# A change to a kernel

A Trainium2 kernel in raw Bass. Each change is traced through the code before it is run; then its result is given, and at the end why.

## The inputs

From the reference program:

~~~python
kernel_name = 'mk_sandwich_d1_jaxref_r8_9905da'
_drawn_inputs = setup_inputs
def setup_inputs(seed: int=0):
    np.random.seed(seed)
    _w = jnp.asarray
    def _L0_attn_setup():
        import jax, jax.numpy as jnp
        import numpy as np
        B, N, D = (8, 256, 128)
        key = jax.random.key(seed)
        k1, k2, k3, k4 = jax.random.split(key, 4)
        data = jax.random.normal(k1, (B, N, D), dtype=jnp.float32)
        W1 = jax.random.normal(k2, (1, D), dtype=jnp.float32) * 0.02
        b1 = jnp.zeros((D,), dtype=jnp.float32)
        W2 = jax.random.normal(k3, (2 * D, D), dtype=jnp.float32) * 0.02
        return {'data': data, 'W1': W1, 'b1': b1, 'W2': W2}
    _L0_attn_in = _L0_attn_setup()
    def _L0_ffn_setup():
        import jax, jax.numpy as jnp
        import numpy as np
        D_IN, D_HID = (128, 512)
        def _ternary(key, shape):
            return jax.random.randint(key, shape, -1, 2).astype(jnp.float32)
        def _tlin(x, w, s):
            return jnp.einsum('bsi,oi->bso', x, w) * s
        key = jax.random.key(seed)
        ks = jax.random.split(key, 12)
        inv = lambda fan: 1.0 / np.sqrt(fan).astype(np.float32)
        return {'x': jax.random.normal(ks[0], (4, 256, D_IN), dtype=jnp.float32), 'w1_w': _ternary(ks[1], (D_HID, D_IN)), 'w1_s': jax.random.uniform(ks[2], (D_HID,), dtype=jnp.float32) * inv(D_IN), 'w2_w': _ternary(ks[3], (D_HID, D_IN)), 'w2_s': jax.random.uniform(ks[4], (D_HID,), dtype=jnp.float32) * inv(D_IN), 'h1_w': _ternary(ks[5], (D_HID, D_HID)), 'h1_s': jax.random.uniform(ks[6], (D_HID,), dtype=jnp.float32) * inv(D_HID), 'h2_w': _ternary(ks[7], (D_HID, D_HID)), 'h2_s': jax.random.uniform(ks[8], (D_HID,), dtype=jnp.float32) * inv(D_HID), 'w3_w': _ternary(ks[9], (D_IN, D_HID)), 'w3_s': jax.random.uniform(ks[10], (D_IN,), dtype=jnp.float32) * inv(D_HID)}
    _L0_ffn_in = _L0_ffn_setup()
    _d = {'L0_attn_data': _L0_attn_in['data'], 'L0_attn_W1': _L0_attn_in['W1'], 'L0_attn_b1': _L0_attn_in['b1'], 'L0_attn_W2': _L0_attn_in['W2'], 'L0_ffn_w1_w': _L0_ffn_in['w1_w'], 'L0_ffn_w1_s': _L0_ffn_in['w1_s'], 'L0_ffn_w2_w': _L0_ffn_in['w2_w'], 'L0_ffn_w2_s': _L0_ffn_in['w2_s'], 'L0_ffn_h1_w': _L0_ffn_in['h1_w'], 'L0_ffn_h1_s': _L0_ffn_in['h1_s'], 'L0_ffn_h2_w': _L0_ffn_in['h2_w'], 'L0_ffn_h2_s': _L0_ffn_in['h2_s'], 'L0_ffn_w3_w': _L0_ffn_in['w3_w'], 'L0_ffn_w3_s': _L0_ffn_in['w3_s']}
    _x0 = _d['L0_attn_data']
    _d['L0_attn_data'] = jax.random.normal(jax.random.fold_in(jax.random.key(seed), 1), (2, 1024, 128), dtype=_x0.dtype)
    del _x0
    return _d
def setup_inputs(seed=0):
    import zlib
    import numpy as np
    out = dict(_drawn_inputs(seed))
    spreads = {'L0_attn_b1': (0.0, 0.269)}
    factors = {}
    for name, (base, spread) in spreads.items():
        noise = np.random.default_rng([zlib.crc32(name.encode()), seed]).standard_normal(out[name].shape)
        drawn = base * np.exp(spread * noise) if base else spread * noise
        out[name] = jnp.asarray(drawn.astype(out[name].dtype))
    for name, factor in factors.items():
        out[name] = (out[name] * factor).astype(out[name].dtype)
    return out
~~~

## The kernel

This version passes the check below. Parts that the changes do not touch are left out, as marked.

~~~python
from contextlib import ExitStack
import concourse.bass as bass
from concourse import mybir
ALU = mybir.AluOpType
ACT = mybir.ActivationFunctionType
AX = mybir.AxisListType
F32 = mybir.dt.float32
F16 = mybir.dt.float16
I32 = mybir.dt.int32
U16 = mybir.dt.uint16
P = 128
EPS = 1e-5
MIN_SQ = 1e-12
N_SCALE = 256.0
W_SCALE = 64.0
LO_SCALE = 2048.0
WARM_UP = 16
A_SCALE = 4096.0
GT = 4
GW = GT * P
def build(nc, data, identity, cols, attn_w, up_w, h1_w, h2_w, w3_w, s3_row, out):
    D = data.shape[1]
    HID = w3_w.shape[0]
    assert D == P
    M = HID // P
    G = data.shape[0] // GW
    BG = 2
    B = G // BG
    BT = BG * GT
    BW = BG * GW
    NR = BG * GT
    UP_TURNS = BG * M
    NS = 2 * HID // 512 + 2 * M + M * D // 512
    x_dram = data.rearrange("(g p t) d -> g p t d", p=P, t=GT)
    out_dram = out.rearrange("(g p t) d -> g p t d", p=P, t=GT)
    with ExitStack() as ctx:
        def sb(name, shape, dt=F32):
            return ctx.enter_context(nc.sbuf_tensor(name, shape, dt))
        def sem(name):
            return ctx.enter_context(nc.semaphore(name))
# ... lines 41 to 69 left out
        root3 = sb("root3", [P, GT // 2])
        gq = sb("gq", [P, G, GT])
        base = sb("base", [P, 3, G, GT])
        rstd = sb("rstd", [P, 3, G, GT])
# ... lines 74 to 82 left out
        z_pos = sb("z_pos", [P, 2, GW])
        sp = sb("sp", [P, 2, GW])
        sp_hi = sb("sp_hi", [P, 2, GW], F16)
        sp_lo = sb("sp_lo", [P, 2, GW], F16)
        y = sb("y", [P, 2, GT, D])
        y2 = sb("y2", [P, 2, GT, D])
        a_hi = sb("a_hi", [P, G, GW], F16)
        a_lo = sb("a_lo", [P, G, GW], F16)
        silu_f = sb("silu_f", [P, 4, GW])
        gelu_f = sb("gelu_f", [P, 4, GW])
        ho_hi = sb("ho_hi", [P, BG, M, GW], F16)
        ho_lo = sb("ho_lo", [P, BG, M, GW], F16)
        he_hi = sb("he_hi", [P, BG, M, GW], F16)
        he_lo = sb("he_lo", [P, BG, M, GW], F16)
        sink = sb("sink", [P, 2 * G * M + M])
        ps_row = ctx.enter_context(nc.psum_tensor("ps_row", [P, 2, 512], F32))
        ps_two = ctx.enter_context(nc.psum_tensor("ps_two", [P, 2, 512], F32))
        ps_up = ctx.enter_context(nc.psum_tensor("ps_up", [P, 4, 512], F32))
        x_in = [sem(f"x_in{g}") for g in range(G)]
        x0_rest_in = sem("x0_rest_in")
        ident_in, cols_in, aw_in, s3_in, up_in, h1_in, h2_in, w3_in = (
            sem(n) for n in ("ident_in", "cols_in", "aw_in", "s3_in", "up_in", "h1_in", "h2_in", "w3_in"))
        ones_set = sem("ones_set")
        warm_set = sem("warm_set")
        pool_step = sem("pool_step")
        vec_step = sem("vec_step")
        z_abs_ready = sem("z_abs_ready")
        z_exp_ready = sem("z_exp_ready")
        rstd_ready = [None] + [sem(f"rstd_ready{n}") for n in (1, 2, 3)]
        centred3 = sem("centred3")
        base_ready = [sem(f"base_ready{n}") for n in range(4)]
        root_ready = sem("root_ready")
        root3_ready = sem("root3_ready")
# ... lines 116 to 153 left out
        up_ready = sem("up_ready")
        silu_done = sem("silu_done")
        gate_done = sem("gate_done")
        up_hi_ready = sem("up_hi_ready")
        up_lo_ready = sem("up_lo_ready")
        hid_ready = sem("hid_ready")
        gelu_done = sem("gelu_done")
        hid_hi_ready = sem("hid_hi_ready")
        hid_lo_ready = sem("hid_lo_ready")
        down_ready = sem("down_ready")
        down_read = sem("down_read")
        half_ready = sem("half_ready")
        out_stored = sem("out_stored")
        off_up = 0
        off_hid = [2 * HID, 2 * HID + M * HID]
        off_w3 = 2 * HID + 2 * M * HID
        blocks = [(off_up, off_hid[0], up_in), (off_hid[0], off_hid[1], h1_in),
                  (off_hid[1], off_w3, h2_in), (off_w3, off_w3 + M * D, w3_in)]
        parts = [(c, min(1024, c1 - c)) for c0, c1, _ in blocks for c in range(c0, c1, 1024)]
        act_high = [(c, loaded) for c0, c1, loaded in blocks[:2] for c in range(c0, c1, 1024)]
        vec_high = [i for i, (c, _) in enumerate(parts) if c >= off_hid[1]]
        def scaled(c):
            return c - 2 * HID
        def half_cols(h):
            return slice(0, GW) if h is None else slice(h * GW // 2, (h + 1) * GW // 2)
        def tiles(h):
            return range(GT) if h is None else range(h * GT // 2, (h + 1) * GT // 2)
        turns = []
        last_downs = []
        for b in range(B):
            last = (b + 1) * BG - 1
            for layer in range(2):
                for g in range(b * BG, last + 1):
                    halves = (0, 1) if layer == 1 and g == G - 1 else (None,)
                    for h in halves:
                        for m in range(M):
                            if layer == 1 and g == last and m == 2:
                                if b == B - 1:
                                    last_downs.append(("down", last, 0) if h == 1 else ("down", last - 1, None))
                                else:
                                    turns.append(("down", last - 1, None))
                            turns.append(("hidden", layer, g, m, h))
            (turns if b < B - 1 else last_downs).append(("down", last, None if b < B - 1 else 1))
        hids = [turn[1:] for turn in turns if turn[0] == "hidden"]
        downs = [turn[1:] for turn in turns + last_downs if turn[0] == "down"]
        def hid_index(layer, g, m, h=None):
            return hids.index((layer, g, m, h))
        def down_bank(g, h=None):
            if g < G - BG:
                return ps_two[:, turns.index(("down", g, h)) % 2]
            return ps_row[:, last_downs.index(("down", g, h)) % 2]
        def turn_read(turn):
            kind, *what = turns[turn]
            if kind == "down":
                return down_read, downs.index(tuple(what)) + 1
            return gelu_done, hids.index(tuple(what)) + 1
        def gate_tile(n):
            return gate_f[:, n % 4]
        def row_bank(g):
            return ps_two[:, g] if g < BG else ps_row[:, g % BG]
        def row_tiles(g):
            return row_bank(g).rearrange("p (t d) -> p t d", t=GT)
        def n_bank(g):
            return ps_two[:, g % BG]
        def up_bank(m, j):
            return ps_up[:, 2 * ((m + 1) % 2) + j]
        block = ctx.enter_context(nc.Block())
        @block.sync
        def _(sync):
            sync.dma_start(x[:, 0, 0:GT // 2], x_dram[0][:, 0:GT // 2]).then_inc(x_in[0], 16)
            sync.dma_start(x[:, 1], x_dram[1]).then_inc(x_in[1], 16)
            sync.dma_start(ident[:], identity).then_inc(ident_in, 16)
            sync.dma_start(x[:, 2], x_dram[2]).then_inc(x_in[2], 16)
            sync.dma_start(x[:, 3], x_dram[3]).then_inc(x_in[3], 16)
            sync.dma_start(aw[:].rearrange("p (k n) -> p k n", k=2), attn_w).then_inc(aw_in, 16)
            sync.dma_start(col[:], cols).then_inc(cols_in, 16)
            sync.dma_start(wf[:, 0:off_hid[0]], up_w).then_inc(up_in, 16)
            for off, w, s in ((off_hid[0], h1_w, h1_in), (off_hid[1], h2_w, h2_in)):
                sync.dma_start(wf[:, off:off + M * HID].rearrange("p (k n) -> p k n", k=M),
                               w.rearrange("(k p) n -> p k n", p=P)).then_inc(s, 16)
            sync.dma_start(wf[:, off_w3:off_w3 + M * D].rearrange("p (k n) -> p k n", k=M),
                           w3_w.rearrange("(k p) n -> p k n", p=P)).then_inc(w3_in, 16)
            sync.dma_start(s3b[:], s3_row.partition_broadcast(P)).then_inc(s3_in, 16)
            for g in range(BG):
                sync.wait_ge(half_ready, 2 * (g + 1))
                sync.dma_start(out_dram[g], x1[:, g]).then_inc(out_stored, 16)
            for g in range(BG, G):
                for half in range(2):
                    sync.wait_ge(half_ready, 2 * g + half + 1)
                    t = slice(half * GT // 2, (half + 1) * GT // 2)
                    sync.dma_start(out_dram[g][:, t], x1[:, g, t]).then_inc(out_stored, 16)
            sync.wait_ge(out_stored, 16 * (BG + 2 * (G - BG)))
        @block.gpsimd
        def _(pool):
            steps = [0]
            def step(ins):
                steps[0] += 1
                ins.then_inc(pool_step, 1)
                return steps[0]
            def row_length(g):
                pool.wait_ge(pow0_ready, g + 1)
                s = step(nc.gpsimd.tensor_tensor(gq[:, g], pow0[:, g, 0:GT], pow0[:, g, GT:2 * GT], ALU.mult))
                pool.wait_ge(pool_step, s)
                nc.gpsimd.tensor_tensor(gq[:, g], gq[:, g], base0[:, g, 0:GT], ALU.mult).then_inc(gq_ready, 1)
            def rstd_pow(n, g, h=None):
                pool.wait_ge(base_ready[n], g + 1)
                t = slice(tiles(h)[0], tiles(h)[-1] + 1)
                nc.gpsimd.tensor_tensor(rstd[:, n - 1, g, t], base[:, n - 1, g, t], neg_half[:, t],
                                        ALU.pow).then_inc(rstd_ready[n], 1)
            def normalise(n, g, src, dst, r, ts, done):
                s = step(nc.gpsimd.tensor_scalar(neg_mean[:, n, g], mv[:, n, g, :, 0], -1.0, 0.0,
                                                 ALU.mult, ALU.add))
                pool.wait_ge(pool_step, s)
                for t in ts:
                    ins = nc.gpsimd.tensor_scalar(dst[:, t], src[:, t], neg_mean[:, n, g, t:t + 1], r[:, t:t + 1],
                                                  ALU.add, ALU.mult)
                ins.then_inc(done, 1)
            def n_rows(g):
                pool.wait_ge(pow0_ready, g + 1)
                normalise(0, g, x[:, g], nrm[:, g], pow0[:, g, 0:GT], range(GT), n_rows_pool)
            def shift(g):
                pool.wait_ge(base_ready[2], g + 1)
                s = step(nc.gpsimd.tensor_scalar(neg_mean[:, 2, g], mv[:, 2, g, :, 0], -1.0, 0.0,
                                                 ALU.mult, ALU.add))
                pool.wait_ge(rstd_ready[2], g + 1)
                pool.wait_ge(pool_step, s)
                nc.gpsimd.tensor_tensor(shift2[:, g], neg_mean[:, 2, g], rstd[:, 1, g],
                                        ALU.mult).then_inc(shift2_ready, 1)
            nc.gpsimd.memset(warm[:], 0.0).then_inc(warm_set, 1)
            nc.gpsimd.memset(ones[:], 1.0).then_inc(ones_set, 1)
            pool.wait_ge(pool_step, step(nc.gpsimd.memset(neg_half[:], -0.5)))
            n_rows(2)
            n_rows(3)
            row_length(0)
            row_length(1)
            row_length(2)
            row_length(3)
            rstd_pow(1, 0)
            rstd_pow(2, 0)
            rstd_pow(1, 1)
            rstd_pow(2, 1)
            rstd_pow(1, 2)
            rstd_pow(1, 3)
            rstd_pow(2, 2)
            shift(2)
            rstd_pow(2, 3)
            shift(3)
            rstd_pow(3, 0)
            rstd_pow(3, 1)
            rstd_pow(3, 2)
            rstd_pow(3, 3, 0)
        @block.scalar
        def _(act):
            def root(g):
                act.wait_ge(base_ready[0], g + 1)
                nc.scalar.activation(root0[:, g], base0[:, g], ACT.Sqrt).then_inc(root_ready, 1)
            def last_root(h):
                act.wait_ge(base_ready[3], G + h)
                t = slice(tiles(h)[0], tiles(h)[-1] + 1)
                nc.scalar.activation(root3[:], base[:, 2, G - 1, t], ACT.Sqrt).then_inc(root3_ready, 1)
            def n_rows(g, ts):
                act.wait_ge(shift0_ready, 1)
                for t in ts:
                    ins = nc.scalar.activation(nrm[:, g, t], x[:, g, t], ACT.Identity, bias=shift0[:, t:t + 1],
                                               scale=pow0[:, g, t:t + 1])
                ins.then_inc(n_rows_act, 1)
            def n_high(g):
                act.wait_ge(nT_ready, g + 1)
                nc.scalar.copy(n_hi[:, g * GW:(g + 1) * GW], n_bank(g)).then_inc(n_hi_ready, 1)
            def relu_sums(b, rs):
                for i in rs:
                    n = b * NR + i
                    act.wait_ge(sim_ready, n + 1)
                    if n >= 2:
                        act.wait_ge(relu_done, n - 1)
                    pair = ps_up[:, 2 * (n % 2):2 * (n % 2) + 2].rearrange("p a n -> p (a n)")
                    nc.scalar.activation(relu_sink[:, n % 2], pair, ACT.Relu,
                                         accum_out=rows[:, b, i:i + 1]).then_inc(relu_done, 1)
            def attn_weights_high():
                act.wait_ge(aw_c_ready, 1)
                nc.scalar.copy(aw_hi[:], aw_c[:]).then_inc(aw_hi_ready, 1)
            def weights_high(i):
                c, loaded = act_high[i]
                act.wait_ge(loaded, 16)
                nc.scalar.activation(w_hi[:, c:c + 1024], wf[:, c:c + 1024], ACT.Copy,
                                     scale=W_SCALE).then_inc(w_hi_act, 1)
            def weights_scaled(i):
                c, loaded = act_high[i]
                act.wait_ge(loaded, 16)
                nc.scalar.activation(w_his[:, scaled(c):scaled(c) + 1024], wf[:, c:c + 1024], ACT.Copy,
                                     scale=W_SCALE / LO_SCALE).then_inc(w_his_act, 1)
            def norm2(g):
                act.wait_ge(shift2_ready, g - BG + 1)
                for t in range(GT):
                    ins = nc.scalar.activation(nrm[:, g, t], x1[:, g, t], ACT.Identity, bias=shift2[:, g, t:t + 1],
                                               scale=rstd[:, 1, g, t:t + 1])
                ins.then_inc(norm2_act, 1)
            def z_size(g):
                act.wait_ge(count_ready, g + 1)
                act.wait_ge(colk_ready, 1)
                if g >= 2:
                    act.wait_ge(sp_ready, g - 1)
                w1c, b1c = colk[:, 4 * M:4 * M + 1], col[:, 4 * M + 1:4 * M + 2]
                nc.scalar.activation(z_abs[:, g % 2], ps_row[:, g % 2], ACT.Abs, bias=b1c,
                                     scale=w1c).then_inc(z_abs_ready, 1)
            def z_positive(g):
                act.wait_ge(z_abs_ready, g + 1)
                w1c, b1c = colk[:, 4 * M:4 * M + 1], col[:, 4 * M + 1:4 * M + 2]
                nc.scalar.activation(z_pos[:, g % 2], ps_row[:, g % 2], ACT.Relu, bias=b1c,
                                     scale=w1c).then_inc(z_read, 1)
            def softplus_exp(g):
                z = z_abs[:, g % 2]
                act.wait_ge(z_abs_ready, g + 1)
                nc.scalar.activation(z, z, ACT.Exp, scale=-1.0).then_inc(z_exp_ready, 1)
            def softplus_ln(g):
                z = z_abs[:, g % 2]
                act.wait_ge(z_exp_ready, g + 1)
                nc.scalar.activation(z, z, ACT.Ln, bias=1.0).then_inc(softplus_log, 1)
            def a_high(g):
                act.wait_ge(aT_ready, g + 1)
                nc.scalar.activation(a_hi[:, g], row_bank(g), ACT.Copy, scale=A_SCALE).then_inc(a_hi_ready, 1)
            def silu(g, ms):
                for m in ms:
# ... lines 377 to 380 left out
                    if g < BG:
                        nc.scalar.activation(silu_f[:, n % 4], up_bank(m, 0), ACT.Silu,
                                             scale=colk[:, m:m + 1]).then_inc(silu_done, 1)
                    else:
                        nc.scalar.activation(silu_f[:, n % 4], up_bank(m, 0), ACT.Tanh,
                                             scale=colk[:, 4 * M + 1 + m:4 * M + 2 + m]).then_inc(silu_done, 1)
            def up_hi(g, m):
                n = M * g + m
                act.wait_ge(gate_done, n + 1)
                if g >= BG:
                    act.wait_ge(down_ready, g - BG + 1)
                nc.scalar.activation(ho_hi[:, g % BG, m], gate_tile(n), ACT.Copy,
                                     scale=1.0 / LO_SCALE).then_inc(up_hi_ready, 1)
            def gelu(layer, g, ms=range(M), h=None):
                dst = (he_hi, ho_hi)[layer]
                scale = colk[:, (2 + layer) * M:(3 + layer) * M]
                for m in ms:
                    n = hid_index(layer, g, m, h)
                    src = ps_two[:, turns.index(("hidden", layer, g, m, h)) % 2, half_cols(h)]
                    act.wait_ge(hid_ready, n + 1)
                    nc.scalar.activation(dst[:, g % BG, m, half_cols(h)], src, ACT.Gelu,
                                         scale=scale[:, m:m + 1]).then_inc(hid_hi_ready, 1)
                    if n >= 4:
                        act.wait_ge(hid_lo_ready, n - 3)
                    nc.scalar.activation(gelu_f[:, n % 4, half_cols(h)], src, ACT.Gelu,
                                         scale=scale[:, m:m + 1]).then_inc(gelu_done, 1)
            nc.scalar.dma_start(x[:, 0, GT // 2:GT], x_dram[0][:, GT // 2:GT]).then_inc(x0_rest_in, 16)
            root(0)
            n_rows(0, [0, 1])
            root(1)
            n_rows(0, [2, 3])
# ... lines 412 to 520 left out
            gelu(1, 2, [3])
            gelu(1, 3, [0], 0)
            gelu(1, 3, [1], 0)
            gelu(1, 3, [2], 0)
            gelu(1, 3, [3], 0)
            gelu(1, 3, [0], 1)
            gelu(1, 3, [1], 1)
            gelu(1, 3, [2], 1)
            gelu(1, 3, [3], 1)
            last_root(1)
        @block.tensor
        def _(pe):
            def n_transpose(g):
                if g == 0:
                    pe.wait_ge(ident_in, 16)
                if g == 0:
                    pe.wait_ge(n_rows_act, 2)
                elif g < BG:
                    pe.wait_ge(n_rows_vec, g)
                else:
                    pe.wait_ge(n_rows_pool, g - 1)
                    pe.wait_ge(n_lo_ready, g - 1)
                for t in range(GT):
                    mm = nc.tensor.transpose(n_bank(g)[:, t * P:(t + 1) * P], nrm[:, g, t], ident[:])
                mm.then_inc(nT_ready, 1)
# ... lines 546 to 558 left out
            def similarity(b, rs):
                for i in rs:
                    sim_half(b, i, 0)
                    sim_half(b, i, 1)
            def counter(g):
# ... lines 564 to 573 left out
                mm.then_inc(count_ready, 1)
            def row_product(dst, hi, lo, w, first):
                for t in range(GT):
                    o = dst[:, t * P:(t + 1) * P]
# ... lines 578 to 584 left out
            def attn_data(g):
                if g == 0:
                    pe.wait_ge(aw_lo_ready, 1)
                pe.wait_ge(n_lo_ready, g + 1)
                if g < BG:
                    pe.wait_ge(n_lo_ready, g + 3)
                else:
                    pe.wait_ge(z_read, g + 1)
                c = slice(g * GW, (g + 1) * GW)
                row_product(row_bank(g), n_hi[:, c], n_lo[:, c], slice(0, D), True).then_inc(pa_ready, 1)
            def attn_counter(g):
                pe.wait_ge(sp_hi_ready, g + 1)
                pe.wait_ge(sp_lo_ready, g + 1)
                pe.wait_ge(data_scaled, g + 1)
                row_product(row_bank(g), sp_hi[:, g % 2], sp_lo[:, g % 2],
                            slice(D, 2 * D), False).then_inc(pb_ready, 1)
            def a_transpose(g):
                if g < BG:
                    pe.wait_ge(norm2_vec, g + 1)
                else:
                    pe.wait_ge(norm2_act, g - BG + 1)
                for t in range(GT):
                    mm = nc.tensor.transpose(row_bank(g)[:, t * P:(t + 1) * P], nrm[:, g, t], ident[:])
                mm.then_inc(aT_ready, 1)
            def product(dst, w_col, w_for_lo, hi, lo, first, last, general):
                w = slice(w_col, w_col + P)
                nc.tensor.matmul(dst, w_hi[:, w], hi, start=first, stop=False)
                if general:
                    nc.tensor.matmul(dst, w_lo[:, w], hi, start=False, stop=False)
                return nc.tensor.matmul(dst, w_for_lo, lo, start=False, stop=last)
            def low_parts(general, off):
                if general:
                    pe.wait_ge(w_lo_ready, sum(c < off for c, _ in parts))
            def up(g, general, ms=range(M)):
# ... lines 619 to 622 left out
                for m in ms:
# ... lines 624 to 628 left out
                    for j in range(2):
                        c = off_up + j * HID + m * P
                        product(up_bank(m, j), c, w_hi[:, c:c + P], a_hi[:, g], a_lo[:, g],
                                True, True, general).then_inc(up_ready, 1)
            def hidden(layer, g, general, ms=range(M), h=None):
                src_hi, src_lo = ((ho_hi, ho_lo), (he_hi, he_lo))[layer]
                low_parts(general, off_hid[layer] + M * HID)
                if layer == 0:
                    pe.wait_ge(w_hi_act, len(act_high))
                    pe.wait_ge(w_his_act, len(act_high) - 1)
                else:
                    pe.wait_ge(w_his_vec, len(vec_high) - 1)
                for m in ms:
                    turn = turns.index(("hidden", layer, g, m, h))
                    if turn >= 2:
                        pe.wait_ge(*turn_read(turn - 2))
                    else:
                        pe.wait_ge(a_lo_ready, turn + 1)
                    for k in range(M):
                        if m == 0 and layer == 0:
                            pe.wait_ge(up_hi_ready, M * g + k + 1)
                            pe.wait_ge(up_lo_ready, M * g + k + 1)
                        elif m == 0:
                            pe.wait_ge(hid_hi_ready, hid_index(0, g, k) + 1)
                            pe.wait_ge(hid_lo_ready, hid_index(0, g, k) + 1)
                        c = off_hid[layer] + k * HID + m * P
                        mm = product(ps_two[:, turn % 2, half_cols(h)], c, w_his[:, scaled(c):scaled(c) + P],
                                     src_hi[:, g % BG, k, half_cols(h)], src_lo[:, g % BG, k, half_cols(h)], k == 0,
                                     k == M - 1, general)
                    mm.then_inc(hid_ready, 1)
            def down(g, general, h=None):
                low_parts(general, off_w3 + M * D)
                pe.wait_ge(w_his_vec, len(vec_high))
                if g < G - BG:
                    pe.wait_ge(*turn_read(turns.index(("down", g, h)) - 2))
                elif last_downs.index(("down", g, h)) < 2:
                    pe.wait_ge(a_lo_ready, G)
                else:
                    pe.wait_ge(down_read, BG + last_downs.index(("down", g, h)) - 1)
                for k in range(M):
                    pe.wait_ge(hid_hi_ready, hid_index(1, g, k, h) + 1)
                    pe.wait_ge(hid_lo_ready, hid_index(1, g, k, h) + 1)
                    w = slice(off_w3 + k * D, off_w3 + (k + 1) * D)
                    ws = slice(scaled(w.start), scaled(w.stop))
                    for t in tiles(h):
                        o = down_bank(g, h)[:, t * P:(t + 1) * P]
                        c = slice(t * P, (t + 1) * P)
                        hi, lo = ho_hi[:, g % BG, k, c], ho_lo[:, g % BG, k, c]
                        nc.tensor.matmul(o, hi, w_hi[:, w], start=(k == 0 and t == tiles(h)[0]), stop=False)
                        if general:
                            nc.tensor.matmul(o, hi, w_lo[:, w], start=False, stop=False)
                        mm = nc.tensor.matmul(o, lo, w_his[:, ws], start=False,
                                              stop=(k == M - 1 and t == tiles(h)[-1]))
                mm.then_inc(down_ready, 1)
            def flag_total():
                pe.wait_ge(lo_any_ready, 1)
                pe.wait_ge(ones_set, 1)
                nc.tensor.matmul(ps_row[0:1, 1, 0:2], lo_any[:, 0:1], ones[:, 0:2], start=True,
                                 stop=True).then_inc(lo_all_ready, 1)
            def flag_value():
                pe.wait_ge(flag_ready, 1)
                return pe.value_load(flag[0:1, 0:1].bitcast(I32), min_val=0, max_val=2**31 - 1)
            def ffn(general):
# ... lines 692 to 745 left out
                hidden(1, 3, general, [0], 0)
                down(2, general)
                hidden(1, 3, general, [1], 0)
                hidden(1, 3, general, [2], 0)
                hidden(1, 3, general, [3], 0)
                hidden(1, 3, general, [0], 1)
                hidden(1, 3, general, [1], 1)
                down(3, general, 0)
                hidden(1, 3, general, [2], 1)
                hidden(1, 3, general, [3], 1)
                down(3, general, 1)
            def keep_busy(n):
                for _ in range(n):
                    nc.tensor.matmul(ps_row[:, 1], warm[:, 0:P], warm[:], start=True, stop=True)
            pe.wait_ge(warm_set, 1)
            keep_busy(WARM_UP)
            n_transpose(0)
            n_transpose(1)
            sim_half(0, 0, 0)
            sim_half(0, 0, 1)
            sim_half(0, 1, 0)
# ... lines 767 to 797 left out
        def _(dve):
            steps = [0]
            def step(ins):
                steps[0] += 1
                ins.then_inc(vec_step, 1)
                return steps[0]
            def moments(n, g, src, ts=range(GT)):
                for t in ts:
                    s = step(nc.vector.bn_stats(stats[:, n, g % 2, t], src[:, t]))
                for t in ts:
                    dve.wait_ge(vec_step, s - ts[-1] + t)
                    e = step(nc.vector.bn_aggr(mv[:, n, g, t], stats[:, n, g % 2, t]))
                dve.wait_ge(vec_step, e)
            def moments_plus(n, g, src, eps, ts=range(GT)):
                moments(n, g, src, ts)
                t = slice(ts[0], ts[-1] + 1)
                nc.vector.tensor_scalar(base[:, n - 1, g, t], mv[:, n, g, t, 1], eps, None,
                                        ALU.add).then_inc(base_ready[n], 1)
            stats_step = {}
            def ln0_stats(g):
                dve.wait_ge(x_in[g], 16)
                for t in range(GT):
                    if g == 0 and t == GT // 2:
                        dve.wait_ge(x0_rest_in, 16)
                    stats_step[g] = step(nc.vector.bn_stats(stats[:, 0, g % 2, t], x[:, g, t]))
            def ln0(g):
                for t in range(GT):
                    dve.wait_ge(vec_step, stats_step[g] - (GT - 1) + t)
                    e = step(nc.vector.bn_aggr(mv[:, 0, g, t], stats[:, 0, g % 2, t]))
                dve.wait_ge(vec_step, e)
                var = mv[:, 0, g, :, 1]
                k = 1.0 / (N_SCALE * N_SCALE)
                step(nc.vector.tensor_scalar(small[:, g], var, EPS, MIN_SQ * k, ALU.add, ALU.mult))
                s = step(nc.vector.tensor_scalar(base0[:, g, GT:2 * GT], var, EPS, None, ALU.add))
                dve.wait_ge(vec_step, s)
                nc.vector.scalar_tensor_tensor(out=base0[:, g, 0:GT], in0=var, scalar=D * k, in1=small[:, g],
                                               op0=ALU.mult, op1=ALU.max).then_inc(base_ready[0], 1)
            def inverse_root(g):
                dve.wait_ge(root_ready, g + 1)
                nc.vector.reciprocal(pow0[:, g], root0[:, g]).then_inc(pow0_ready, 1)
                if g == 0:
                    dve.wait_ge(pow0_ready, 1)
                    nc.vector.scalar_tensor_tensor(out=shift0[:], in0=mv[:, 0, 0, :, 0], scalar=-1.0,
                                                   in1=pow0[:, 0, 0:GT], op0=ALU.mult,
                                                   op1=ALU.mult).then_inc(shift0_ready, 1)
            def n_rows(g):
                dve.wait_ge(pow0_ready, g + 1)
                for t in range(GT):
                    ins = nc.vector.tensor_scalar(nrm[:, g, t], x[:, g, t], mv[:, 0, g, t, 0:1],
                                                  pow0[:, g, t:t + 1], ALU.subtract, ALU.mult)
                ins.then_inc(n_rows_vec, 1)
            def n_low(g):
                dve.wait_ge(n_hi_ready, g + 1)
                c = slice(g * GW, (g + 1) * GW)
                nc.vector.tensor_tensor(n_lo[:, c], n_bank(g), n_hi[:, c], ALU.subtract).then_inc(n_lo_ready, 1)
            def softplus_sum(g):
                dve.wait_ge(softplus_log, g + 1)
                dve.wait_ge(z_read, g + 1)
                if g >= 2:
                    dve.wait_ge(sp_lo_ready, g - 1)
                nc.vector.tensor_tensor(sp[:, g % 2], z_abs[:, g % 2], z_pos[:, g % 2], ALU.add).then_inc(sp_ready, 1)
            def softplus_hi(g):
                dve.wait_ge(sp_ready, g + 1)
                if g >= 2:
                    dve.wait_ge(pb_ready, g - 1)
                nc.vector.tensor_copy(sp_hi[:, g % 2], sp[:, g % 2]).then_inc(sp_hi_ready, 1)
            def softplus_low(g):
                dve.wait_ge(sp_hi_ready, g + 1)
                nc.vector.tensor_tensor(sp_lo[:, g % 2], sp[:, g % 2], sp_hi[:, g % 2],
                                        ALU.subtract).then_inc(sp_lo_ready, 1)
            def scale_data(g):
                dve.wait_ge(pa_ready, g + 1)
                dve.wait_ge(gq_ready, g + 1)
                nc.vector.tensor_tensor(row_tiles(g), row_tiles(g),
                                        gq[:, g].unsqueeze(2).to_broadcast([P, GT, D]), ALU.mult).then_inc(data_scaled, 1)
            def attn_moments(g):
                dve.wait_ge(pb_ready, g + 1)
                moments_plus(1, g, row_tiles(g), EPS * W_SCALE * W_SCALE)
            def centre3(g, ts):
                t = slice(ts[0], ts[-1] + 1)
                nc.vector.tensor_tensor(y2[:, g % 2, t], y[:, g % 2, t],
                                        mv[:, 3, g, t, 0].unsqueeze(2).to_broadcast([P, len(ts), D]),
                                        ALU.subtract).then_inc(centred3, 1)
            def residual(g):
                dve.wait_ge(rstd_ready[1], g + 1)
                for t in range(GT):
                    s = step(nc.vector.scalar_tensor_tensor(out=x1[:, g, t], in0=row_tiles(g)[:, t],
                                                            scalar=rstd[:, 0, g, t:t + 1], in1=x[:, g, t],
                                                            op0=ALU.mult, op1=ALU.add))
                dve.wait_ge(vec_step, s)
            def moments2(g):
                moments_plus(2, g, x1[:, g], EPS)
            def norm2(g):
                dve.wait_ge(rstd_ready[2], g + 1)
                for t in range(GT):
                    ins = nc.vector.tensor_scalar(nrm[:, g, t], x1[:, g, t], mv[:, 2, g, t, 0:1],
                                                  rstd[:, 1, g, t:t + 1], ALU.subtract, ALU.mult)
                ins.then_inc(norm2_vec, 1)
            def scaled_low(dst, src, hi, n):
                return nc.vector.tensor_tensor_reduce(dst, src, hi, LO_SCALE, 0.0, ALU.subtract, ALU.max,
                                                      sink[:, n:n + 1])
            def a_low(g):
                dve.wait_ge(a_hi_ready, g + 1)
                nc.vector.scalar_tensor_tensor(out=a_lo[:, g], in0=row_bank(g), scalar=A_SCALE, in1=a_hi[:, g],
                                               op0=ALU.mult, op1=ALU.subtract).then_inc(a_lo_ready, 1)
            def gate(g, m):
# ... lines 904 to 910 left out
                if g >= BG:
                    dve.wait_ge(vec_step, step(nc.vector.scalar_tensor_tensor(
                        out=silu_f[:, n % 4], in0=silu_f[:, n % 4], scalar=1.0, in1=up_bank(m, 0), op0=ALU.add,
                        op1=ALU.mult)))
# ... lines 915 to 917 left out
            def gate_low(g, m):
                n = M * g + m
                dve.wait_ge(up_hi_ready, n + 1)
                nc.vector.scalar_tensor_tensor(out=ho_lo[:, g % BG, m], in0=ho_hi[:, g % BG, m],
                                               scalar=-LO_SCALE, in1=gate_tile(n), op0=ALU.mult,
                                               op1=ALU.add).then_inc(up_lo_ready, 1)
            def hid_low(layer, g, ms=range(M), h=None):
                src, dst = ((he_hi, he_lo), (ho_hi, ho_lo))[layer]
                for m in ms:
                    n = hid_index(layer, g, m, h)
                    dve.wait_ge(gelu_done, n + 1)
                    scaled_low(dst[:, g % BG, m, half_cols(h)], gelu_f[:, n % 4, half_cols(h)], src[:, g % BG, m, half_cols(h)], n).then_inc(hid_lo_ready, 1)
            def ffn_out(g, h=None):
                dve.wait_ge(down_ready, downs.index((g, h)) + 1)
                if g == 0:
                    dve.wait_ge(s3_in, 16)
                ts = tiles(h)
                nc.vector.tensor_tensor(y[:, g % 2, ts[0]:ts[-1] + 1],
                                        down_bank(g, h)[:, half_cols(h)].rearrange("p (t d) -> p t d", t=len(ts)),
                                        s3b[:].unsqueeze(1).to_broadcast([P, len(ts), D]),
                                        ALU.mult).then_inc(down_read, 1)
            def ffn_moments(g, h=None):
                dve.wait_ge(down_read, downs.index((g, h)) + 1)
                moments_plus(3, g, y[:, g % 2], EPS * W_SCALE * W_SCALE, tiles(h))
                centre3(g, tiles(h))
            def result(g, h=None):
                ts = tiles(h)
                if h == 1:
                    dve.wait_ge(root3_ready, 1)
                    t = slice(ts[0], ts[-1] + 1)
                    dve.wait_ge(vec_step, step(nc.vector.reciprocal(rstd[:, 2, g, t], root3[:])))
                else:
                    dve.wait_ge(rstd_ready[3], g + 1)
                dve.wait_ge(centred3, g + 1 + (h or 0))
                for t in ts:
                    ins = nc.vector.scalar_tensor_tensor(out=x1[:, g, t], in0=y2[:, g % 2, t],
                                                         scalar=rstd[:, 2, g, t:t + 1], in1=x1[:, g, t],
                                                         op0=ALU.mult, op1=ALU.add)
                    if t % 2:
                        ins.then_inc(half_ready, 1)
            def weights_high(i):
                c, w = parts[i]
                loaded = [s for c0, c1, s in blocks if c0 <= c < c1][0]
                dve.wait_ge(loaded, 16)
                nc.vector.tensor_scalar(w_hi[:, c:c + w], wf[:, c:c + w], W_SCALE, None,
                                        ALU.mult).then_inc(w_hi_vec, 1)
                nc.vector.tensor_scalar(w_his[:, scaled(c):scaled(c) + w], wf[:, c:c + w], W_SCALE / LO_SCALE, None,
                                        ALU.mult).then_inc(w_his_vec, 1)
            def weights_low(i):
                c, w = parts[i]
                if c < off_hid[1]:
                    dve.wait_ge(w_hi_act, i + 1)
                else:
                    dve.wait_ge(w_hi_vec, vec_high.index(i) + 1)
                nc.vector.scalar_tensor_tensor(out=w_lo[:, c:c + w], in0=wf[:, c:c + w], scalar=W_SCALE,
                                               in1=w_hi[:, c:c + w], op0=ALU.mult,
                                               op1=ALU.subtract).then_inc(w_lo_ready, 1)
            def weights_rest(i):
                c, w = parts[i]
                loaded = [s for c0, c1, s in blocks if c0 <= c < c1][0]
                dve.wait_ge(loaded, 16)
                s = step(nc.vector.tensor_reduce(lo_most[:, i:i + 1], wf[:].bitcast(U16)[:, 2 * c:2 * (c + w):2],
                                                 AX.X, ALU.max))
                if i == len(parts) - 1:
                    dve.wait_ge(vec_step, s)
                    nc.vector.tensor_reduce(lo_any[:], lo_most[:], AX.X, ALU.max).then_inc(lo_any_ready, 1)
            def flag_out():
                dve.wait_ge(lo_all_ready, 1)
                nc.vector.tensor_copy(flag[:], ps_row[0:1, 1, 0:1]).then_inc(flag_ready, 1)
            def attn_weights():
                dve.wait_ge(aw_in, 16)
                for k in range(2):
                    s = step(nc.vector.bn_stats(aw_stats[:, k], aw[:, k * D:(k + 1) * D]))
                dve.wait_ge(vec_step, s)
                for k in range(2):
                    s = step(nc.vector.bn_aggr(aw_mv[:, k], aw_stats[:, k]))
                dve.wait_ge(vec_step, s)
                for k in range(2):
                    ins = nc.vector.tensor_scalar(aw_c[:, k * D:(k + 1) * D], aw[:, k * D:(k + 1) * D],
                                                  aw_mv[:, k, 0:1], W_SCALE, ALU.subtract, ALU.mult)
                ins.then_inc(aw_c_ready, 1)
            def attn_weights_low():
                dve.wait_ge(aw_hi_ready, 1)
                nc.vector.tensor_tensor(aw_lo[:], aw_c[:], aw_hi[:], ALU.subtract).then_inc(aw_lo_ready, 1)
            def columns():
# ... lines 1003 to 1006 left out
                s = step(nc.vector.tensor_scalar(colk[:, 4 * M + 1:5 * M + 1], col[:, 0:M], 0.5 / (W_SCALE * A_SCALE), None,
                                                 ALU.mult))
                dve.wait_ge(vec_step, s)
                step(nc.vector.tensor_tensor(colk[:, 5 * M + 1:6 * M + 1], colk[:, 4 * M + 1:5 * M + 1],
                                             colk[:, M:2 * M], ALU.mult))
                step(nc.vector.tensor_scalar(colk[:, 2 * M:4 * M], col[:, 2 * M:4 * M], 1.0 / W_SCALE, None,
                                             ALU.mult))
                nc.vector.tensor_scalar(colk[:, 4 * M:4 * M + 1], col[:, 4 * M:4 * M + 1],
                                        1.0 / (N_SCALE * N_SCALE), None, ALU.mult).then_inc(colk_ready, 1)
            ln0_stats(0)
            ln0(0)
# ... lines 1018 to 1151 left out
            ffn_out(2)
            ffn_moments(2)
            hid_low(1, 3, [0], 0)
            hid_low(1, 3, [1], 0)
            hid_low(1, 3, [2], 0)
            result(2)
            hid_low(1, 3, [3], 0)
            hid_low(1, 3, [0], 1)
            ffn_out(3, 0)
            ffn_moments(3, 0)
            hid_low(1, 3, [1], 1)
            hid_low(1, 3, [2], 1)
            hid_low(1, 3, [3], 1)
            ffn_out(3, 1)
            ffn_moments(3, 1)
            result(3, 0)
            result(3, 1)
def kernel(**inputs):
    import numpy as np
    import concourse.bacc as bacc
    from concourse.bass_utils import run_bass_kernel_spmd
    f = {n.removeprefix("L0_"): np.asarray(a) for n, a in inputs.items()}
    tokens = f["attn_data"].reshape(-1, f["attn_data"].shape[-1])
    columns = [f[n].reshape(-1, P).T for n in ("ffn_w1_s", "ffn_w2_s", "ffn_h1_s", "ffn_h2_s", "attn_W1", "attn_b1")]
    arrays = {
        "data": tokens,
        "identity": np.eye(P, dtype=np.float32),
        "cols": np.concatenate(columns, axis=1),
        "attn_w": f["attn_W2"].reshape(2, P, P).transpose(1, 0, 2),
        "up_w": np.concatenate([f["ffn_w1_w"].T, f["ffn_w2_w"].T], axis=1),
        "h1_w": f["ffn_h1_w"].T,
        "h2_w": f["ffn_h2_w"].T,
        "w3_w": f["ffn_w3_w"].T,
        "s3_row": f["ffn_w3_s"],
    }
    arrays = {n: np.ascontiguousarray(a) for n, a in arrays.items()}
    nc = bacc.Bacc("TRN2", target_bir_lowering=False, num_devices=1)
    dram = [nc.dram_tensor(n, a.shape, mybir.dt.from_np(a.dtype), kind="ExternalInput").ap()
            for n, a in arrays.items()]
    out = nc.dram_tensor("out", tokens.shape, F32, kind="ExternalOutput").ap()
    build(nc, *dram, out)
    r = run_bass_kernel_spmd(nc, [arrays], core_ids=[0])
    return r.results[0]["out"].reshape(f["attn_data"].shape)
~~~

## The check

Each version is built for the chip and then run in the instruction-level simulator with its race detector on. The run must end, and the outputs must be finite and agree with the reference within bounds. A version can fail by a data race, a semaphore race, a deadlock, NaN or inf, wrong values, a read of memory that it has not written, or a refusal by the build. The simulator fills memory that was never written with NaN and refuses most reads of bytes that still belong to an earlier tile.

## Change 1, to the kernel above

~~~diff
--- before.py
+++ after.py
@@ -94,7 +94,7 @@
         ho_lo = sb("ho_lo", [P, BG, M, GW], F16)
         he_hi = sb("he_hi", [P, BG, M, GW], F16)
         he_lo = sb("he_lo", [P, BG, M, GW], F16)
-        sink = sb("sink", [P, 2 * G * M + M])
+        sink = sb("sink", [P, 2 * G * M + 2 * M])
         ps_row = ctx.enter_context(nc.psum_tensor("ps_row", [P, 2, 512], F32))
         ps_two = ctx.enter_context(nc.psum_tensor("ps_two", [P, 2, 512], F32))
         ps_up = ctx.enter_context(nc.psum_tensor("ps_up", [P, 4, 512], F32))
@@ -160,6 +160,7 @@
         gelu_done = sem("gelu_done")
         hid_hi_ready = sem("hid_hi_ready")
         hid_lo_ready = sem("hid_lo_ready")
+        last_hi_ready = sem("last_hi_ready")
         down_ready = sem("down_ready")
         down_read = sem("down_read")
         half_ready = sem("half_ready")
@@ -175,25 +176,26 @@
         def scaled(c):
             return c - 2 * HID
         def half_cols(h):
-            return slice(0, GW) if h is None else slice(h * GW // 2, (h + 1) * GW // 2)
+            return slice(tiles(h)[0] * P, (tiles(h)[-1] + 1) * P)
         def tiles(h):
-            return range(GT) if h is None else range(h * GT // 2, (h + 1) * GT // 2)
+            return range(GT) if h is None else range(*PIECES[h])
+        PIECES = ((0, 2), (2, 3), (3, 4))
         turns = []
         last_downs = []
         for b in range(B):
             last = (b + 1) * BG - 1
             for layer in range(2):
                 for g in range(b * BG, last + 1):
-                    halves = (0, 1) if layer == 1 and g == G - 1 else (None,)
-                    for h in halves:
+                    pieces = range(len(PIECES)) if layer == 1 and g == G - 1 else (None,)
+                    for h in pieces:
                         for m in range(M):
                             if layer == 1 and g == last and m == 2:
                                 if b == B - 1:
-                                    last_downs.append(("down", last, 0) if h == 1 else ("down", last - 1, None))
+                                    last_downs.append(("down", last, h - 1) if h else ("down", last - 1, None))
                                 else:
                                     turns.append(("down", last - 1, None))
                             turns.append(("hidden", layer, g, m, h))
-            (turns if b < B - 1 else last_downs).append(("down", last, None if b < B - 1 else 1))
+            (turns if b < B - 1 else last_downs).append(("down", last, None if b < B - 1 else len(PIECES) - 1))
         hids = [turn[1:] for turn in turns if turn[0] == "hidden"]
         downs = [turn[1:] for turn in turns + last_downs if turn[0] == "down"]
         def hid_index(layer, g, m, h=None):
@@ -238,11 +240,11 @@
                 sync.wait_ge(half_ready, 2 * (g + 1))
                 sync.dma_start(out_dram[g], x1[:, g]).then_inc(out_stored, 16)
             for g in range(BG, G):
-                for half in range(2):
-                    sync.wait_ge(half_ready, 2 * g + half + 1)
-                    t = slice(half * GT // 2, (half + 1) * GT // 2)
+                for h, ts in enumerate(PIECES if g == G - 1 else ((0, 2), (2, 4))):
+                    sync.wait_ge(half_ready, 2 * g + h + 1)
+                    t = slice(*ts)
                     sync.dma_start(out_dram[g][:, t], x1[:, g, t]).then_inc(out_stored, 16)
-            sync.wait_ge(out_stored, 16 * (BG + 2 * (G - BG)))
+            sync.wait_ge(out_stored, 16 * (BG + 2 * (G - 1 - BG) + len(PIECES)))
         @block.gpsimd
         def _(pool):
             steps = [0]
@@ -256,7 +258,7 @@
                 pool.wait_ge(pool_step, s)
                 nc.gpsimd.tensor_tensor(gq[:, g], gq[:, g], base0[:, g, 0:GT], ALU.mult).then_inc(gq_ready, 1)
             def rstd_pow(n, g, h=None):
-                pool.wait_ge(base_ready[n], g + 1)
+                pool.wait_ge(base_ready[n], g + 1 + (h or 0))
                 t = slice(tiles(h)[0], tiles(h)[-1] + 1)
                 nc.gpsimd.tensor_tensor(rstd[:, n - 1, g, t], base[:, n - 1, g, t], neg_half[:, t],
                                         ALU.pow).then_inc(rstd_ready[n], 1)
@@ -302,6 +304,7 @@
             rstd_pow(3, 1)
             rstd_pow(3, 2)
             rstd_pow(3, 3, 0)
+            rstd_pow(3, 3, 1)
         @block.scalar
         def _(act):
             def root(g):
@@ -310,7 +313,7 @@
             def last_root(h):
                 act.wait_ge(base_ready[3], G + h)
                 t = slice(tiles(h)[0], tiles(h)[-1] + 1)
-                nc.scalar.activation(root3[:], base[:, 2, G - 1, t], ACT.Sqrt).then_inc(root3_ready, 1)
+                nc.scalar.activation(root3[:, 0:1], base[:, 2, G - 1, t], ACT.Sqrt).then_inc(root3_ready, 1)
             def n_rows(g, ts):
                 act.wait_ge(shift0_ready, 1)
                 for t in ts:
@@ -398,8 +401,9 @@
                     n = hid_index(layer, g, m, h)
                     src = ps_two[:, turns.index(("hidden", layer, g, m, h)) % 2, half_cols(h)]
                     act.wait_ge(hid_ready, n + 1)
-                    nc.scalar.activation(dst[:, g % BG, m, half_cols(h)], src, ACT.Gelu,
-                                         scale=scale[:, m:m + 1]).then_inc(hid_hi_ready, 1)
+                    if not h:
+                        nc.scalar.activation(dst[:, g % BG, m, half_cols(h)], src, ACT.Gelu,
+                                             scale=scale[:, m:m + 1]).then_inc(hid_hi_ready, 1)
                     if n >= 4:
                         act.wait_ge(hid_lo_ready, n - 3)
                     nc.scalar.activation(gelu_f[:, n % 4, half_cols(h)], src, ACT.Gelu,
@@ -527,7 +531,11 @@
             gelu(1, 3, [1], 1)
             gelu(1, 3, [2], 1)
             gelu(1, 3, [3], 1)
-            last_root(1)
+            gelu(1, 3, [0], 2)
+            gelu(1, 3, [1], 2)
+            gelu(1, 3, [2], 2)
+            gelu(1, 3, [3], 2)
+            last_root(2)
         @block.tensor
         def _(pe):
             def n_transpose(g):
@@ -666,7 +674,10 @@
                 else:
                     pe.wait_ge(down_read, BG + last_downs.index(("down", g, h)) - 1)
                 for k in range(M):
-                    pe.wait_ge(hid_hi_ready, hid_index(1, g, k, h) + 1)
+                    if h:
+                        pe.wait_ge(last_hi_ready, (h - 1) * M + k + 1)
+                    else:
+                        pe.wait_ge(hid_hi_ready, hid_index(1, g, k, h) + 1)
                     pe.wait_ge(hid_lo_ready, hid_index(1, g, k, h) + 1)
                     w = slice(off_w3 + k * D, off_w3 + (k + 1) * D)
                     ws = slice(scaled(w.start), scaled(w.stop))
@@ -753,7 +764,12 @@
                 down(3, general, 0)
                 hidden(1, 3, general, [2], 1)
                 hidden(1, 3, general, [3], 1)
+                hidden(1, 3, general, [0], 2)
+                hidden(1, 3, general, [1], 2)
                 down(3, general, 1)
+                hidden(1, 3, general, [2], 2)
+                hidden(1, 3, general, [3], 2)
+                down(3, general, 2)
             def keep_busy(n):
                 for _ in range(n):
                     nc.tensor.matmul(ps_row[:, 1], warm[:, 0:P], warm[:], start=True, stop=True)
@@ -926,6 +942,10 @@
                 for m in ms:
                     n = hid_index(layer, g, m, h)
                     dve.wait_ge(gelu_done, n + 1)
+                    if h:
+                        nc.vector.tensor_copy(dst[:, g % BG, m, half_cols(h)],
+                                              gelu_f[:, n % 4, half_cols(h)]).then_inc(last_hi_ready, 1)
+                        dve.wait_ge(last_hi_ready, (h - 1) * M + m + 1)
                     scaled_low(dst[:, g % BG, m, half_cols(h)], gelu_f[:, n % 4, half_cols(h)], src[:, g % BG, m, half_cols(h)], n).then_inc(hid_lo_ready, 1)
             def ffn_out(g, h=None):
                 dve.wait_ge(down_ready, downs.index((g, h)) + 1)
@@ -942,18 +962,18 @@
                 centre3(g, tiles(h))
             def result(g, h=None):
                 ts = tiles(h)
-                if h == 1:
+                if h == 2:
                     dve.wait_ge(root3_ready, 1)
                     t = slice(ts[0], ts[-1] + 1)
-                    dve.wait_ge(vec_step, step(nc.vector.reciprocal(rstd[:, 2, g, t], root3[:])))
+                    dve.wait_ge(vec_step, step(nc.vector.reciprocal(rstd[:, 2, g, t], root3[:, 0:1])))
                 else:
-                    dve.wait_ge(rstd_ready[3], g + 1)
+                    dve.wait_ge(rstd_ready[3], g + 1 + (h or 0))
                 dve.wait_ge(centred3, g + 1 + (h or 0))
                 for t in ts:
                     ins = nc.vector.scalar_tensor_tensor(out=x1[:, g, t], in0=y2[:, g % 2, t],
                                                          scalar=rstd[:, 2, g, t:t + 1], in1=x1[:, g, t],
                                                          op0=ALU.mult, op1=ALU.add)
-                    if t % 2:
+                    if t % 2 or t == ts[-1]:
                         ins.then_inc(half_ready, 1)
             def weights_high(i):
                 c, w = parts[i]
@@ -1162,10 +1182,17 @@
             hid_low(1, 3, [1], 1)
             hid_low(1, 3, [2], 1)
             hid_low(1, 3, [3], 1)
+            hid_low(1, 3, [0], 2)
+            hid_low(1, 3, [1], 2)
             ffn_out(3, 1)
             ffn_moments(3, 1)
             result(3, 0)
+            hid_low(1, 3, [2], 2)
+            hid_low(1, 3, [3], 2)
             result(3, 1)
+            ffn_out(3, 2)
+            ffn_moments(3, 2)
+            result(3, 2)
 def kernel(**inputs):
     import numpy as np
     import concourse.bacc as bacc
~~~

### Trace

1. Diff in order.
   - `sink` grows to 2GM+2M columns, and semaphore `last_hi_ready` is added.
   - `half_cols`, `tiles` and `PIECES` split group 3 of layer 1 into tiles 0-1, 2 and 3.
   - The turn lists get three pieces, and `last_downs` gets `h - 1`.
   - Sync stores one slice per piece and raises the `out_stored` total.
   - `rstd_pow` waits by piece, and Pool adds `rstd_pow(3, 3, 1)`.
   - `last_root` writes `root3[:, 0:1]`.
   - ScalarE skips its fp16 Gelu write when h is 1 or 2, and its calls are extended.
   - `down` waits on `last_hi_ready` for those pieces, and the PE order is extended.
   - `hid_low` adds a `tensor_copy` on VectorE.
   - `result` and the closing VectorE calls are extended.

2. Sizes and indices: the data is 2048 rows, so G=4, B=2, M=4 and GT=4. Hidden indices are 0-15 for b=0, 16-23 for layer 0 of g2 and g3, 24-27 for layer 1 of g2, and 28-31, 32-35 and 36-39 for the three pieces. That is 40 entries, and `sink` has 32+8=40 columns, so index 39 fits. `PIECES` is assigned after the function bodies but before the first call, so the name resolves.

3. Does `last_downs` match the PE order? At m=2 of pieces 0, 1 and 2 it gets (2,None), (3,0) and (3,1), then (3,2) at the end. The banks are `ps_row` 0, 1, 0, 1. PE calls down(2), down(3,0), down(3,1), down(3,2), the same order. The third waits `down_read >= 3`, which is the read of down(2). The fourth waits 4, which is the read of (3,0). Each bank is drained before its next `start=True`. The PSUM page of the Trainium skill says such a start clears the written bits of the whole bank. With one tile per piece, the start falls at k=0 on t=2 or t=3, and nothing else is live in that bank.

4. Hidden banks: b=0 uses turns 0-17, so the pieces take turns 30-33, 34-37 and 38-41. Turn 38 waits on the Gelu of turn 36, `gelu_done >= 35`. ScalarE still increments `gelu_done` once per hidden index after its only remaining read of the bank. Reuse of `ps_two` is ordered.

5. Could the removed `hid_hi_ready` increments starve a wait? It now ends at 32. Waits for layer 0 of g3 reach 24, and those of down(3,0) reach 32. Pieces 1 and 2 use `last_hi_ready`, where down(3,1) asks 1-4 and down(3,2) asks 5-8. `hid_low` supplies exactly eight, in order.

6. Final order across engines: VectorE does `hid_low` n=36 and 37 before `ffn_out(3, 1)`. PE does hidden piece 2, m=0 and 1, before down(3,1), and those need only Gelus n=34 and 35. ScalarE n=36 needs `hid_lo_ready >= 33`, supplied by `hid_low` n=32, already issued. down(3,2) needs n=38 and 39, which precede `ffn_out(3, 2)`. No cycle appears.

7. Counts of the tail: `base_ready[3]` runs 1-3 for g0-g2, then 4, 5, 6. Pool waits 4 and 5, and `last_root(2)` waits 4+2=6. `rstd_ready[3]` reaches 5, which `result(3, 1)` asks for. `centred3` is asked for 4, 5 and 6. `half_ready` is 6 after g2, then 7, 8, 9 from t=1, 2, 3, matching Sync's 2*3+h+1. Stores number 2+2+3=7, and the last wait is 16*7. These all close.

8. Shapes for one tile: `moments` with `range(2, 3)` waits on `s`. The `y` rearrange uses t=1 on 128 columns. `root3[:, 0:1]` and `base[:, 2, 3, 3:4]` are both [P,1]. The SBUF-to-SBUF copy from fp32 to fp16 on VectorE is legal; the VectorE pages of the Trainium skill list cast among its operations.

9. Which buffer does the new copy fill? The unpack is `src, dst = ((he_hi, he_lo), (ho_hi, ho_lo))[layer]`. At layer 1, `src` is `ho_hi` and `dst` is `ho_lo`. The added `nc.vector.tensor_copy(dst[...], gelu_f...)` therefore writes `ho_lo`. In `gelu`, the same name `dst` means `ho_hi`, and that write is now skipped. Nobody writes the layer 1 high part for columns 256:512 of `ho_hi[:, 1, m]`.

10. What is in those bytes? `up_hi(3, m)` wrote the whole width of `ho_hi[:, 1, m]` with the gated up-projection of group 3. Piece 0's Gelu replaces columns 0:256 only. So columns 256:512 are initialized, finite and stale, and there is no NaN. PE's reads follow `up_hi_ready`, and nothing writes them concurrently, so no race arises. The copy into `ho_lo` is followed by `scaled_low` after a wait on `last_hi_ready`, so that overwrite is ordered too.

11. Does the low part compensate? `scaled_low` computes (gelu_f - ho_hi)*2048 with the stale high U, and `down` forms U*w + (g-U)*2048*w/2048. Algebraically this returns g. The loss is in the fp16 rounding of (g-U)*2048. Overflow would need |g-U| above about 32. Inputs are normalised, and ternary weights are scaled by uniform/sqrt(128), so U stays around 10 at most. Overflow is not indicated.

12. Size of the error: U has an rms near 0.15. The two hidden layers with uniform/sqrt(512) scales and near-zero Gelu, whose slope is about one half, shrink g to roughly 0.01. Fp16 rounding relative to U is of order 1e-4 of 0.15, or 2e-5, against a g near 0.01. That is about 2e-3 of g instead of the near-fp32 split. The final layer norm rescales the small y up to order one, so rows of tiles 2 and 3 of group 3 carry errors of some 1e-3 typically and up to about 1e-2 at the extremes. The bound of the check is not printed. The hi/lo splitting throughout suggests that plain fp16 error was not acceptable, and this error is larger still.

13. Weighing: all waits, banks and counts close. The fault certain on every schedule is the copy into `ho_lo` that leaves `ho_hi` stale. It yields finite output with lost precision, partly masked by the low-part subtraction. Wrong values is the forecast, with some chance that a loose bound admits it.

Verdict before the run: it gives wrong values (chance of passing: 30 in 100).

### Result

The version passed the check.

## Why change 1 passed

A near version read memory that it had not written, or went out of bounds:

~~~text
RuntimeError: Attempt to read data for sbuf tensor base (id: 37) accessed memory that's uninitialized
~~~

From that version to this one:

~~~diff
--- before.py
+++ after.py
@@ -259,5 +259,5 @@
                 nc.gpsimd.tensor_tensor(gq[:, g], gq[:, g], base0[:, g, 0:GT], ALU.mult).then_inc(gq_ready, 1)
             def rstd_pow(n, g, h=None):
-                pool.wait_ge(base_ready[n], g + 1)
+                pool.wait_ge(base_ready[n], g + 1 + (h or 0))
                 t = slice(tiles(h)[0], tiles(h)[-1] + 1)
                 nc.gpsimd.tensor_tensor(rstd[:, n - 1, g, t], base[:, n - 1, g, t], neg_half[:, t],
~~~

The easiest place to break is Pool's added `rstd_pow(3, 3, 1)`. For group 3, `base_ready[3]` is incremented once per piece: it is 3 after groups 0 to 2, then 4, 5 and 6. Piece 1 covers tile 2, so its `base` column is written by the increment to 5. The wait `pool.wait_ge(base_ready[n], g + 1 + (h or 0))` asks for 5.

The near version asked for `g + 1`, or 4, which piece 0 already supplies. Pool could then read tile 2 of `base` before VectorE wrote it, and the message names `base` as uninitialized. The counting rule comes from the code and the uninitialized read from the message. The result is handed on by `rstd_ready[3]`, which reaches 5, the value `result(3, 1)` waits for.

The stale high part is also real. The new copy fills `ho_lo`, then `scaled_low` overwrites it with (gelu_f - ho_hi) * 2048. `down` adds `ho_hi` times `w_hi` and the low part times `w_his`, whose scale is `W_SCALE / LO_SCALE`. The ternary weights are exact in fp16, so the old `ho_hi` cancels, leaving rounding. With weights that are not exact in fp16, the `general` branch would also add `ho_hi` times `w_lo`, and that term would not cancel. The simulator accepted that rounding; its size was not measured.

On a chip. No chip run of this version is shown, and a pass in the simulator leaves that open.

The trace in hindsight. Step 12 went wrong. It took "The hi/lo splitting throughout suggests that plain fp16 error was not acceptable" as a bound, though the step itself says the bound is not printed. Step 11 had already derived that the stale value cancels, which holds for these weights although it left out the `w_lo` term of the `general` branch, and step 12's own typical error was only some 1e-3, from rough magnitudes. The jump from there to a failure had no line behind it.

The printed `result` also adds the normalised term to `x1`, so the error is to be weighed against the whole output, which step 12 did not do. The printed code could show the cancellation and a small error, but not the exact tolerance; it gave grounds to lean towards a pass.

Step 9 is right that `dst` is `ho_lo` there, and the passing version still has this stale `ho_hi`. Step 13 calls that fault certain; what was certain is the stale operand, not a wrong result. Step 7 counted the Pool wait correctly, 4 then 5, but did not single it out as the riskiest new read.

To carry over. When a piece of work is split, check that each wait for a piece's own increment of a shared counter grows with the piece index. When a high part of a hi/lo split is stale but finite, check whether the low part is computed from that same stale value before forecasting wrong values.
